# Mixer layer norm: per-batch row statistics moved from the Vector engine to the Scalar engine, computed as accumulated sums in two passes

A Trainium2 kernel in raw Bass, reviewed for correctness before it was run.

## The reference

~~~python
import numpy as np
import jax
import jax.numpy as jnp
def _softmax(x, axis=-1):
    return jax.nn.softmax(x, axis=axis)
def _gelu(x):
    return jax.nn.gelu(x, approximate=True)
def _silu(x):
    return jax.nn.silu(x)
def _sigmoid(x):
    return jax.nn.sigmoid(x)
def _layernorm(x, axis=-1, eps=1e-05):
    m = jnp.mean(x, axis=axis, keepdims=True)
    v = jnp.var(x, axis=axis, keepdims=True)
    return (x - m) / jnp.sqrt(v + eps)
def _scatter_add(tgt, idx, src, axis=0):
    return tgt.at[idx].add(src)
def _segment_sum(src, seg, n):
    return jax.ops.segment_sum(src, seg, n)
kernel_name = 'mk_macaron_d1_jaxref_r4_932f1e'
def setup_inputs(seed: int=0):
    np.random.seed(seed)
    _w = jnp.asarray
    def _L0_attn_setup():
        import jax, jax.numpy as jnp
        from jax import lax
        import numpy as np
        INPUT_DIM, STATE_DIM, CONV_K, EXPAND = (256, 16, 4, 2)
        INNER = INPUT_DIM * EXPAND
        BATCH, SEQ = (2, 512)
        key = jax.random.key(seed)
        ks = jax.random.split(key, 6)
        x = jax.random.normal(ks[0], (BATCH, SEQ, INPUT_DIM), jnp.float32)
        W_in = jax.random.normal(ks[1], (2 * INNER, INPUT_DIM), jnp.float32) * 0.02
        conv_w = jax.random.normal(ks[2], (INNER, 1, CONV_K), jnp.float32) * 0.1
        conv_b = jnp.zeros((INNER,), jnp.float32)
        A_log = jax.random.normal(ks[3], (INNER, STATE_DIM), jnp.float32)
        D = jnp.ones((INNER,), jnp.float32)
        W_out = jax.random.normal(ks[4], (INPUT_DIM, INNER), jnp.float32) * 0.02
        return {'x': x, 'W_in': W_in, 'conv_w': conv_w, 'conv_b': conv_b, 'A_log': A_log, 'D': D, 'W_out': W_out}
    _L0_attn_in = _L0_attn_setup()
    def _L0_ffn_setup():
        import jax, jax.numpy as jnp
        import numpy as np
        SINKHORN_ITERS = 8
        TEMPERATURE = 1.0
        EPS = 1e-06
        def sinkhorn(t):
            t = jnp.log(jnp.clip(t, EPS)) / TEMPERATURE
            for _ in range(SINKHORN_ITERS):
                t = t - jax.nn.logsumexp(t, axis=-2, keepdims=True)
                t = t - jax.nn.logsumexp(t, axis=-1, keepdims=True)
            return jnp.exp(t)
        key = jax.random.key(seed)
        k1, k2, k3 = jax.random.split(key, 3)
        B, N, D, E = (4, 1024, 256, 8)
        x = jax.random.normal(k1, (B, N, D), dtype=jnp.float32)
        gate_w = jax.random.normal(k2, (D, E), dtype=jnp.float32) * D ** (-0.5)
        experts = jax.random.normal(k3, (E, D, D), dtype=jnp.float32) * D ** (-0.5)
        return {'x': x, 'gate_w': gate_w, 'experts': experts}
    _L0_ffn_in = _L0_ffn_setup()
    _d = {'L0_attn_x': _L0_attn_in['x'], 'L0_attn_W_in': _L0_attn_in['W_in'], 'L0_attn_conv_w': _L0_attn_in['conv_w'], 'L0_attn_conv_b': _L0_attn_in['conv_b'], 'L0_attn_A_log': _L0_attn_in['A_log'], 'L0_attn_D': _L0_attn_in['D'], 'L0_attn_W_out': _L0_attn_in['W_out'], 'L0_ffn_gate_w': _L0_ffn_in['gate_w'], 'L0_ffn_experts': _L0_ffn_in['experts']}
    _x0 = _d['L0_attn_x']
    _d['L0_attn_x'] = jax.random.normal(jax.random.fold_in(jax.random.key(seed), 1), (8, 2048, 256), dtype=_x0.dtype)
    del _x0
    return _d
def reference(L0_attn_x, L0_attn_W_in, L0_attn_conv_w, L0_attn_conv_b, L0_attn_A_log, L0_attn_D, L0_attn_W_out, L0_ffn_gate_w, L0_ffn_experts):
    def _L0_attn_ref(x, W_in, conv_w, conv_b, A_log, D, W_out):
        import jax, jax.numpy as jnp
        from jax import lax
        import numpy as np
        INPUT_DIM, STATE_DIM, CONV_K, EXPAND = (256, 16, 4, 2)
        INNER = INPUT_DIM * EXPAND
        BATCH, SEQ = (2, 512)
        b, s, _ = x.shape
        inner = W_in.shape[0] // 2
        K = conv_w.shape[-1]
        state = A_log.shape[1]
        xr = x @ W_in.T
        x_ssm, res = (xr[..., :inner], xr[..., inner:])
        xc = jnp.transpose(x_ssm, (0, 2, 1))
        xc = jnp.pad(xc, ((0, 0), (0, 0), (K - 1, 0)))
        xc = lax.conv_general_dilated(xc, conv_w, (1,), 'VALID', feature_group_count=inner, dimension_numbers=('NCH', 'OIH', 'NCH'))
        x_conv = jax.nn.silu(jnp.transpose(xc, (0, 2, 1)) + conv_b)
        delta = jax.nn.softplus(x_conv)
        A = -jnp.exp(A_log)
        A_d = jnp.exp(delta[..., None] * A)
        Bx = x_conv * x_conv
        def step(h, inp):
            a_t, bx_t, c_t = inp
            h = a_t * h + bx_t[..., None]
            y = c_t * jnp.sum(h, axis=-1)
            return (h, y)
        h0 = jnp.zeros((b, inner, state), x.dtype)
        _, ys = lax.scan(step, h0, (jnp.moveaxis(A_d, 1, 0), jnp.moveaxis(Bx, 1, 0), jnp.moveaxis(x_conv, 1, 0)))
        y_ssm = jnp.moveaxis(ys, 0, 1)
        y = y_ssm * jax.nn.silu(res) + D * x_conv
        return y @ W_out.T
    def _L0_ffn_ref(x, gate_w, experts):
        import jax, jax.numpy as jnp
        import numpy as np
        SINKHORN_ITERS = 8
        TEMPERATURE = 1.0
        EPS = 1e-06
        def sinkhorn(t):
            t = jnp.log(jnp.clip(t, EPS)) / TEMPERATURE
            for _ in range(SINKHORN_ITERS):
                t = t - jax.nn.logsumexp(t, axis=-2, keepdims=True)
                t = t - jax.nn.logsumexp(t, axis=-1, keepdims=True)
            return jnp.exp(t)
        B, N, D = x.shape
        E = gate_w.shape[-1]
        M = N // E
        gate_logits = jnp.einsum('bnd,de->bne', x, gate_w)
        competitive_gates = sinkhorn(gate_logits)
        vals, idx = jax.lax.top_k(jnp.swapaxes(competitive_gates, -1, -2), M)
        gate_values = jnp.swapaxes(vals, -1, -2)
        routed_indices = jnp.swapaxes(idx, -1, -2)
        b_idx = jnp.arange(B)[:, None, None]
        routed = x[b_idx, routed_indices]
        routed = jnp.transpose(routed, (2, 0, 1, 3))
        outputs = jnp.einsum('ebmd,edf->ebmf', routed, experts)
        outputs = outputs * jnp.transpose(gate_values, (2, 0, 1))[..., None]
        vals_bmed = jnp.transpose(outputs, (1, 2, 0, 3))
        routed_back = jnp.zeros_like(x).at[b_idx, routed_indices].set(vals_bmed)
        return routed_back
    x = L0_attn_x
    x = x + 0.5 * _L0_ffn_ref(_layernorm(x, axis=-1), L0_ffn_gate_w, L0_ffn_experts)
    x = x + _L0_attn_ref(_layernorm(x, axis=-1), L0_attn_W_in, L0_attn_conv_w, L0_attn_conv_b, L0_attn_A_log, L0_attn_D, L0_attn_W_out)
    x = x + 0.5 * _L0_ffn_ref(_layernorm(x, axis=-1), L0_ffn_gate_w, L0_ffn_experts)
    return x
_drawn_inputs = setup_inputs
def setup_inputs(seed=0):
    import zlib
    import numpy as np
    out = dict(_drawn_inputs(seed))
    spreads = {'L0_attn_conv_b': (0.0, 0.1), 'L0_attn_D': (1.0, 0.592)}
    factors = {'L0_attn_A_log': 7.58}
    for name, (base, spread) in spreads.items():
        noise = np.random.default_rng([zlib.crc32(name.encode()), seed]).standard_normal(out[name].shape)
        drawn = base * np.exp(spread * noise) if base else spread * noise
        out[name] = jnp.asarray(drawn.astype(out[name].dtype))
    for name, factor in factors.items():
        out[name] = (out[name] * factor).astype(out[name].dtype)
    return out
~~~

## The kernel before

This version passed the check below.

Parts that the change does not touch are left out, as marked.

~~~python
from contextlib import ExitStack
import numpy as np
import concourse.bass as bass
from concourse import mybir
ALU = mybir.AluOpType
ACT = mybir.ActivationFunctionType
F32 = mybir.dt.float32
BF16 = mybir.dt.bfloat16
I32 = mybir.dt.int32
U32 = mybir.dt.uint32
AX = mybir.AxisListType
P = 128
NB = 8
NT = 2048
D = 256
KD = D // P
T = NT // P
E = 8
M = NT // E
NH = M // P
SL = E * NH
R = NB * E
YR = E * (M + 1)
ITERS = 8
INNER = 512
J = INNER // P
N = 16
KC = 4
CH = 512
C = NT // CH
LN_EPS = 1e-5
CLIP = 1e-6
# ... lines 33 to 36 left out
def constants(nc, g, w, ctx):
    def sb(name, shape, dt=F32):
        return ctx.enter_context(nc.sbuf_tensor(name, shape, dt))
# ... lines 40 to 55 left out
    g.passed_dve, g.passed_pool, g.passed_sp = (
        ctx.enter_context(nc.semaphore(n)) for n in ("passed_dve", "passed_pool", "passed_sp"))
    g.loaded, g.gate_loaded = (ctx.enter_context(nc.semaphore(n)) for n in ("weights_loaded", "gate_loaded"))
    with ExitStack() as c2:
        zrow = c2.enter_context(nc.sbuf_tensor("zero_row", [E, D], F32))
        zeroed = ctx.enter_context(nc.semaphore("zeroed"))
        a_loaded = ctx.enter_context(nc.semaphore("a_log_loaded"))
        a_exp = ctx.enter_context(nc.semaphore("a_exp_done"))
        zero_stored = ctx.enter_context(nc.semaphore("zero_rows_stored"))
# ... lines 65 to 90 left out
        def _(act):
            act.wait_ge(a_loaded, 16)
            flat = g.neg_a[:].rearrange("p j n -> p (j n)")
            nc.scalar.activation(flat, flat, ACT.Exp).then_inc(a_exp, 1)
            act.wait_ge(a_exp, 1)
            nc.scalar.mul(flat, flat, -1.0)
def route(nc, g, x, tag):
    x_in = x.rearrange("b (p t) d -> b p t d", t=T)
    xn_out = g.normed.rearrange("(b p t) d -> b p t d", p=P, t=T)
    with ExitStack() as ctx:
        held = nc.snapshot_sems()
        rows = ctx.enter_context(nc.sbuf_tensor(f"gate_rows_{tag}", [P, NT // 2], F32))
# ... lines 103 to 108 left out
def gates_stage(nc, g, x_in, xn_out, rows, tag, ctx):
    def sb(name, shape, dt=F32):
        return ctx.enter_context(nc.sbuf_tensor(f"{name}_{tag}", shape, dt))
    def sem(name):
        return nc.alloc_semaphore(f"{name}_{tag}")
    U = 4
    NB4 = 4
    G2 = T // 2
    LAG = 2
    PARTS = 4
    TP = T // PARTS
# ... lines 120 to 129 left out
    ps_turn = [ctx.enter_context(nc.psum_tensor(f"ps_turn{i}_{tag}", [P, CH], F32)) for i in range(NB4)]
    ps_logit = [ctx.enter_context(nc.psum_tensor(f"ps_logit{i}_{tag}", [P, CH], F32)) for i in range(C)]
# ... lines 132 to 134 left out
    H = 2
    HB = NB // H
# ... lines 137 to 169 left out
    def _(sp):
        for i in range(PARTS):
            sp.dma_start(rows_[0][:, i * TP:(i + 1) * TP, :], x_in[0][:, i * TP:(i + 1) * TP, :]).then_inc(first_in[i], 16)
        for b in range(1, U):
            sp.dma_start(rows_[b][:], x_in[b]).then_inc(row_in[b], 16)
        if tag == "in":
            w = g.weights
# ... lines 177 to 181 left out
        for b in range(NB):
            sp.wait_ge(normed, (b + 1) * T)
            sp.dma_start(xn_out[b], rows_[b % U][:]).then_inc(row_out[b % U], 16)
            if b >= 1 and b - 1 + U < NB:
                sp.wait_ge(row_out[(b - 1) % U], ((b - 1) // U + 1) * 16)
                sp.dma_start(rows_[(b - 1) % U][:], x_in[b - 1 + U]).then_inc(row_in[(b - 1) % U], 16)
        for u in range(U):
            sp.wait_ge(row_out[u], 16 * NB // U)
# ... lines 190 to 195 left out
    def _(dve):
        def copy(b, i):
            dve.wait_ge(turns_done, b * G2 + i + 1)
            dve.wait_ge(logits_done, count(b * G2 + i - NB4 + 1))
            nc.vector.tensor_copy(turned[i % NB4][:].rearrange("p k t n -> p (k t n)"),
                                  ps_turn[i % NB4][:]).then_inc(turned_copied[0], 1)
        def scales(b):
            dve.wait_ge(std_done, b + 1)
            nc.vector.reciprocal(rstd[:, :, b], std[b % 2][:]).then_inc(rstd_done, 1)
            dve.wait_ge(rstd_done, b + 1)
            nc.vector.scalar_tensor_tensor(shift[b % 2][:], moments[b % 2][:, :, 0], -1.0, rstd[:, :, b],
                                           ALU.mult, ALU.mult).then_inc(shift_done, 1)
        nc.vector.memset(eps[:], LN_EPS).then_inc(eps_set, 1)
        for h in range(H):
            nc.vector.memset(r[:, :, h * HB:(h + 1) * HB], 1.0).then_inc(r_done[h], 1)
# ... lines 211 to 214 left out
        for k in range(KD):
            nc.vector.scalar_tensor_tensor(wide[:, k, R - E:R], ps_turn[NB4 - 1][:, 0:E], -1.0 / D, g.gate_w[:, k, :],
                                           ALU.mult, ALU.add).then_inc(wide_set, 1)
        for b in range(NB):
            for t in range(T):
                if t == 0 or (b == 0 and t % TP == 0):
                    dve.wait_ge(*landed(b, t))
                if t == 0 and b >= 2:
                    dve.wait_ge(moments_done, (b - 1) * T)
                nc.vector.bn_stats(stats[b % 2][:, t, :], rows_[b % U][:, t, :]).then_inc(stats_done, 1)
                if b and t == TP:
                    scales(b - 1)
                if t % 4 == 3:
                    copy(b, t // 4 * 2)
            dve.wait_ge(stats_done, (b + 1) * T)
            if b >= 2:
                dve.wait_ge(normed, (b - 1) * T)
            dve.sem_inc(g.passed_dve, 1)
            for t in range(T):
                nc.vector.bn_aggr(moments[b % 2][:, t, :], stats[b % 2][:, t, :]).then_inc(moments_done, 1)
        scales(NB - 1)
        for c in range(0, C, 2):
# ... lines 237 to 241 left out
        for h in range(2):
            s = slice(h * half, (h + 1) * half)
            dve.wait_ge(logits_turned, (h + 1) * T // 2)
            nc.vector.tensor_tensor(flat[:, s, :], ps_turn[h][:].rearrange("p (q e) -> p q e", e=E),
                                    scale[:, s].unsqueeze(2).to_broadcast([P, half, E]), ALU.mult).then_inc(scaled, 1)
        dve.wait_ge(scaled, 2)
        flat = probs[:].rearrange("p t b e -> p (t b e)")
        nc.vector.tensor_scalar(flat, flat, CLIP, None, ALU.max).then_inc(probs_ready, 1)
        def scale_of_experts(h, i):
# ... lines 251 to 253 left out
            nc.vector.tensor_tensor(expert_scale[h][:].rearrange("q b e -> q (b e)"), inverse[h][:],
                                    own[:].rearrange("q b e -> q (b e)"), ALU.mult).then_inc(expert_done[h], 1)
        def sums_of_tokens(h, i):
            part = slice(h * HB, (h + 1) * HB)
# ... lines 258 to 289 left out
    def _(act):
        def copy(b, i):
            act.wait_ge(turns_done, b * G2 + i + 1)
            act.wait_ge(logits_done, count(b * G2 + i - NB4 + 1))
            nc.scalar.copy(turned[i % NB4][:].rearrange("p k t n -> p (k t n)"),
                           ps_turn[i % NB4][:]).then_inc(turned_copied[1], 1)
        def deviation(b):
            act.wait_ge(moments_done, (b + 1) * T)
            nc.scalar.activation(std[b % 2][:], moments[b % 2][:, :, 1], ACT.Sqrt, bias=eps[:, 0:1]).then_inc(std_done, 1)
        def normalise(b, t):
            if t == 0:
                act.wait_ge(shift_done, b + 1)
                act.wait_ge(turns_done, (b + 1) * G2)
            nc.scalar.activation(rows_[b % U][:, t, :], rows_[b % U][:, t, :], ACT.Identity,
                                 bias=shift[b % 2][:, t:t + 1], scale=rstd[:, t, b:b + 1]).then_inc(normed, 1)
        act.wait_ge(eps_set, 1)
        for b in range(NB):
# ... lines 307 to 384 left out
def top_stage(nc, g, rows, tag, ctx):
    def sb(name, shape, dt=F32):
        return ctx.enter_context(nc.sbuf_tensor(f"{name}_{tag}", shape, dt))
    def sem(name):
        return nc.alloc_semaphore(f"{name}_{tag}")
# ... lines 390 to 396 left out
    ps_half = ctx.enter_context(nc.psum_tensor(f"ps_half_{tag}", [P, 2 * NH * P], F32))
# ... lines 398 to 403 left out
    ps_t = ctx.enter_context(nc.psum_tensor(f"ps_t_{tag}", [P, CH], F32))
    ps_v = ctx.enter_context(nc.psum_tensor(f"ps_v_{tag}", [P, CH], F32))
# ... lines 406 to 409 left out
    ps_mirror = ctx.enter_context(nc.psum_tensor(f"ps_mirror_{tag}", [P, 2 * M], F32))
    FINAL = (M.bit_length() - 1) % 2
# ... lines 412 to 528 left out
class RankTable:
    NU, GQ = 4, 8
    GROUPS = R * NH // 8
# ... lines 532 to 569 left out
def rank_tokens(nc, g, dve, k):
    dve.wait_ge(k.part_used, R * NH)
    for half in range(2):
        rows = slice(half * (R // 2), (half + 1) * (R // 2))
        ranks = k.ps[half][:].rearrange("p (r t) -> p r t", t=T)
        nc.vector.scalar_tensor_tensor(k.key[:, rows, :], ranks, float(E),
                                       g.expert_of[:, rows].unsqueeze(2).to_broadcast([P, R // 2, T]), ALU.mult, ALU.add
                                       ).then_inc(k.key_step, 1)
    for half in range(2):
        rows = slice(half * (R // 2), (half + 1) * (R // 2))
        ranks = k.ps[half][:].rearrange("p (r t) -> p r t", t=T)
        dve.wait_ge(k.key_step, half + 1)
        nc.vector.scalar_tensor_tensor(k.key[:, rows, :], ranks, 0.0, k.key[:, rows, :], ALU.is_gt, ALU.mult
                                       ).then_inc(k.key_step, 1)
    dve.wait_ge(k.key_step, 4)
# ... lines 585 to 587 left out
def mixer(nc, g, x, ctx):
    def sb(name, shape, dt=F32):
        return ctx.enter_context(nc.sbuf_tensor(name, shape, dt))
    def sem(name):
        return nc.alloc_semaphore(name)
    def ps(name):
        return ctx.enter_context(nc.psum_tensor(name, [P, CH], F32))
    TH = T // 2
    NF, NC = 3, 4
    NS, NX, NY, NOUT = 6, 3, 2, 2
    LEAD = 7
    SKIP = 36
    FFN, FIRST_FFN = 41, 0
    FILL, READ, PICK = FFN, FFN + 7, FFN - 0
    SET = 35
    EARLY = (J * N - READ + 1) // 2 - 1
    BACK = 15
    JOIN = (BACK + TH + 1, BACK + T + 1)
    STATS = (27, 36)
    COPY_OUT, ADD_OUT = (9, 11, 12, 16, 17, 19, 22, 24), (7, 11, 13, 15, 15, 19, 23, 25)
    PUT_OUT = (1, 3, 5, 9, 11, 13, 15, 17)
    BEGIN = (7, 8, 8, 8)
    GATE, COMBINE = (3, 3, 4, 4), (6, 4, 6, 4)
    SILU = {9: ((0,), 1), 25: ((), 2), 35: ((1,), None), 40: ((2,), 3), 58: ((3,), 4)}
    STEP = {9: 1, 27: 2, 43: 3, 59: 4}
    SQUARE = 12
    SCALE = (29, 38)
    TURN = {31: (0, 1), 33: (2, 3), 37: (4, 5), 39: (6, 7)}
    TURNED = {36: (0, 1), 41: (2, 3), 43: (4, 5), 45: (6, 7)}
# ... lines 617 to 622 left out
    drive = [sb(f"drive{i}", [P, NT]) for i in range(2)]
    x1 = sb("x1", [P, T, D])
    x1t = sb("x1t", [P, KD, NT])
    rows_out = [sb(f"rows_out{i}", [P, 2, D]) for i in range(NOUT)]
    END = NB - 1
    END_PUT = {55: (0, 1, 2), 57: (3, 4), 59: (5, 6), 61: (7,)}
    END_COPY = {59: (0, 1), 61: (2,), 62: (3,), 63: (4, 5, 6, 7)}
    END_ADD = {61: 0, 63: 1}
    picked = [sb(f"picked{i}", [P, D]) for i in range(NX)]
    picked_t = [sb(f"picked_t{i}", [P, KD, P]) for i in range(2)]
    routed = [sb(f"routed{i}", [P, D]) for i in range(NY)]
    expert = [sb(f"expert{i}", [P, KD, D]) for i in range(2)]
    slot_now = sb("slot_now", [P, SL], I32)
    gate_now = sb("gate_now", [P, SL])
    row_now = sb("row_now", [P, T], I32)
    stats = sb("m_stats", [P, T, 6])
    moments = sb("m_moments", [P, T, 2])
    rstd = sb("m_rstd", [P, T])
    shift = sb("m_shift", [P, T])
    eps = sb("m_eps", [P, 1])
    ps_states = ctx.enter_context(nc.psum_tensor("ps_states", [P, NT], F32))
    ps_sum = [ps_states[:, c * CH:(c + 1) * CH] for c in range(C)]
    ps_proj = [ps(f"ps_proj{i}") for i in range(2)]
    def out_bank(r, last):
        return ps_rows[1 - r % 2 if last else 1]
    ps_rows = [ps(f"ps_rows{i}") for i in range(2)]
    decay_ready = sem("decay_ready")
    state_ready = sem("state_ready")
    pair_added = [sem(f"pair_added{i}") for i in range(NC)]
    pair_used, sum_opened, sum_begun = sem("pair_used"), sem("sum_opened"), sem("sum_begun")
    setup = sem("m_setup")
    ssm_done, ssm_copied, conv_done, conv_copied = (sem(n) for n in ("ssm_done", "ssm_copied", "conv_done", "conv_copied"))
# ... lines 655 to 664 left out
    early_x_in = [sem(f"early_x_in{i}") for i in range(2)]
    early_pick_in = [sem(f"early_pick_in{i}") for i in range(SL // 2)]
    early_back_in = [sem(f"early_back_in{i}") for i in range(T // 2)]
    early_normed = [sem(n) for n in ("early_normed_act", "early_normed_dve")]
    early_copied = [sem(n) for n in ("early_copied_act", "early_copied_dve")]
    routed_out = [sem(f"routed_out{i}") for i in range(NY)]
    back_in = [sem(f"back_in{i}") for i in range(2)]
    x_in = [sem(f"m_x_in{i}") for i in range(2)]
    x1_stored = [sem(f"x1_stored{i}") for i in range(2)]
    stats_done, moments_done, log_done, rstd_done, shift_done, normed, x1_turned, x1t_copied = (
        sem(n) for n in ("m_stats_done", "m_moments_done", "m_log_var_done", "m_rstd_done", "m_shift_done",
                         "m_normed", "x1_turned", "x1t_copied"))
    x2_added = [sem(f"x2_added{i}") for i in range(NOUT)]
    end_done, end_copied, end_summed, end_out = (sem(n) for n in ("end_done", "end_copied", "end_summed", "end_out"))
    end_added = [sem(f"end_added{i}") for i in range(2)]
    x_v = x.rearrange("b (p t) d -> b p t d", t=T)
    x2_v = g.x2.rearrange("b (p t) d -> b p t d", t=T)
    routed_v = g.routed[0].rearrange("(m e) d -> e m d", e=E)
    G2 = T // 2
    def early(first, s):
        return state[first + s // TH][:, s % TH * D:(s % TH + 1) * D]
    def early_expert(e):
        return xc[e // 4][:, e % 4 * KD * D:(e % 4 + 1) * KD * D].rearrange("p (k d) -> p k d", k=KD)
    table = RankTable(ints=[drive[1][:, i * P:(i + 1) * P].bitcast(I32) for i in range(2)],
                      floats=[drive[1][:, (2 + i) * P:(3 + i) * P] for i in range(2)],
# ... lines 690 to 694 left out
    PICKED, ROUTED, BROUGHT, NORMED = 0, 2, 4, 0
    ON_ACT = T - 4
    AHEAD = 6
    GROUP = (0, 0, 1, 2, 3, 4, 6)
    none = g.ones[0:1, :].bitcast(BF16)
    GO = G2 // 1
    x1_half = [x1[:, i * TH:(i + 1) * TH, :].rearrange("p t d -> p (t d)") for i in range(2)]
    xc_now = [x1_half[1], xc[3][:], xc[2][:], xc[3][:]]
    y_now = [xc[0][:], res[1][:], xc[2][:], xc[1][:]]
    gate_of = [res[0], res[1], res[0], xc[1]]
    WHEN = {
# ... lines 706 to 748 left out
    def end_rows(k):
        if k < G2:
            return x1[:, 2 * k:2 * k + 2, :].rearrange("p t d -> p (t d)")
        r = k - G2
        return delta[r // 4][:, r % 4 * 2 * D:(r % 4 + 1) * 2 * D]
# ... lines 754 to 774 left out
    def _(sp):
# ... lines 776 to 786 left out
        def store_x1(nb):
            for i in range(2):
                sp.wait_ge(x_in[i], nb * 16)
                sp.dma_start(x2_v[bass.ds(nb, 1), :, i * TH:(i + 1) * TH, :].rearrange("a p t d -> p (a t) d"),
                             x1[:, i * TH:(i + 1) * TH, :]).then_inc(x1_stored[i], 16)
        def body(b, first, more, last):
            if first:
# ... lines 794 to 805 left out
            if more:
                for i in range(2):
                    sp.wait_ge(x_in[i], (b + 1) * 16)
                    sp.sem_inc(g.passed_sp, 1)
                for s in range(EARLY):
# ... lines 811 to 813 left out
        for i in range(2):
            sp.dma_start(x1[:, i * TH:(i + 1) * TH, :], x_v[0, :, i * TH:(i + 1) * TH, :]).then_inc(early_x_in[i], 16)
        for s in range(SL):
            e, h = s // NH, s % NH
            sp.wait_ge(routed_scaled, s + 1)
            sp.dma_start(routed_v[e, 1 + h * P:1 + (h + 1) * P, :], early(ROUTED, s)).then_inc(routed_out[s % NY], 16)
        for i in range(2):
            sp.wait_ge(x1_joined, (i + 1) * TH)
            sp.dma_start(x2_v[0, :, i * TH:(i + 1) * TH, :], x1[:, i * TH:(i + 1) * TH, :]).then_inc(x1_stored[i], 16)
        batches(sp, body)
        for i in range(NOUT):
            sp.wait_ge(x2_added[i], (NB - 1) * 16 * (GO // NOUT))
        sp.wait_ge(end_out, 4 * 16)
    @block.gpsimd
    def _(pool):
# ... lines 829 to 851 left out
        def add_x(nb, i):
            pool.wait_ge(back_in[i], nb * 16 * TH)
            pool.sem_inc(g.passed_pool, 1)
            nc.gpsimd.dma_start(out=x1[:, i * TH:(i + 1) * TH, :],
                                in_=x_v[bass.ds(nb, 1), :, i * TH:(i + 1) * TH, :].rearrange("a p t d -> p (a t) d"),
                                accum_op=ALU.add).then_inc(x_in[i], 16)
        def add_result(b, i):
            if i == 0:
                for half in range(2):
                    pool.wait_ge(x1_stored[half], (b + 1) * 16)
            pool.wait_ge(out_copied, b * G2 + (i + 1) * 1)
            pool.sem_inc(g.passed_pool, 1)
            nc.gpsimd.dma_start(out=x2_v[bass.ds(b, 1), :, 2 * i:2 * i + 2, :].rearrange("a p t d -> p (a t) d"),
                                in_=rows_out[i % NOUT][:], accum_op=ALU.add).then_inc(x2_added[i % NOUT], 16)
        def add_first_units(i):
            pool.wait_ge(x1_stored[0], NB * 16)
            pool.wait_ge(x1_stored[1], NB * 16)
            pool.wait_ge(end_copied, (i + 1) * G2 // 2)
            pool.sem_inc(g.passed_pool, 1)
            nc.gpsimd.dma_start(out=x2_v[END, :, i * TH:(i + 1) * TH, :], in_=x1[:, i * TH:(i + 1) * TH, :],
                                accum_op=ALU.add).then_inc(end_added[i], 16)
        def add_last_unit(i):
# ... lines 874 to 935 left out
    @block.vector
    def _(dve):
        def set_slots(nb):
            for i in range(NX):
                dve.wait_ge(picked_in[i], (nb - 1) * 16 * len(range(i, SL, NX)))
            nc.vector.tensor_copy(slot_now[:], g.slot_token[:, bass.ds(nb, 1), :].rearrange("p a s -> p (a s)")).then_inc(now_set, 1)
            dve.wait_ge(routed_scaled, nb * SL)
            nc.vector.tensor_copy(gate_now[:], g.slot_gate[:, bass.ds(nb, 1), :].rearrange("p a s -> p (a s)")).then_inc(now_set, 1)
        def set_rows(nb):
            for i in range(2):
                dve.wait_ge(back_in[i], (nb - 1) * 16 * TH)
            nc.vector.tensor_copy(row_now[:], g.token_row[:, bass.ds(nb, 1), :].rearrange("p a s -> p (a s)")).then_inc(rows_set, 1)
        def measure(nb, t):
            if t % TH == 0:
                dve.wait_ge(x_in[t // TH], nb * 16)
            nc.vector.bn_stats(stats[:, t, :], x1[:, t, :]).then_inc(stats_done, 1)
        def aggregate(nb, i):
            dve.wait_ge(stats_done, nb * T + (i + 1) * TH)
            dve.sem_inc(g.passed_dve, 1)
            for t in range(i * TH, (i + 1) * TH):
                nc.vector.bn_aggr(moments[:, t, :], stats[:, t, :]).then_inc(moments_done, 1)
        def scales(nb, i):
            half = slice(i * TH, (i + 1) * TH)
            dve.wait_ge(rstd_done, 2 * nb + i + 1)
            dve.wait_ge(moments_done, nb * T + (i + 1) * TH)
            nc.vector.scalar_tensor_tensor(shift[:, half], moments[:, half, 0], -1.0, rstd[:, half], ALU.mult, ALU.mult
                                           ).then_inc(shift_done, 1)
        def gate(b, j):
            u = b * J + j
            last = isinstance(b, int) and u == NB * J - 1
            if not last:
                dve.wait_ge(pair_used, sums_taken(b, (j + 1) * (N // 2) - 1))
            dve.wait_ge(res_gated, u + 1)
            if not last:
                nc.vector.tensor_tensor(gate_of[j][:], ps_states[:], gate_of[j][:], ALU.mult).then_inc(gated, C)
            for c in range(C if last else 0):
                dve.wait_ge(end_summed, c + 1)
                s = slice(c * CH, (c + 1) * CH)
                nc.vector.tensor_tensor(gate_of[j][:, s], ps_sum[c][:], gate_of[j][:, s], ALU.mult).then_inc(gated, 1)
        def combine(b, j):
            u = b * J + j
            dve.wait_ge(gated, (u + 1) * C)
            if j == 0:
                dve.wait_ge(out_done, b * G2)
            nc.vector.scalar_tensor_tensor(y_now[j], gate_of[j][:], g.skip[:, j:j + 1], xc_now[j], ALU.add, ALU.mult
                                           ).then_inc(y_done, 1)
        def finish(b, q):
# ... lines 983 to 986 left out
        def body(b, first, more, last):
            if not last:
                set_rows(b + 1)
            for j in range(J):
                for n in range(N):
# ... lines 992 to 995 left out
                    nc.vector.tensor_tensor_scan(state[held(q)][:], state[held(q)][:], drive[j % 2][:], 0.0,
                                                 ALU.mult, ALU.add).then_inc(state_ready, 1)
                    if not first:
                        finish(b - 1, q)
                    if j and n == GATE[j - 1]:
                        gate(b, j - 1)
                    if j and n == COMBINE[j - 1]:
                        combine(b, j - 1)
                    if last:
                        continue
                    if more and q == SET:
                        set_slots(b + 2)
                    for i in range(2):
                        for t in range(TH):
                            if q == STATS[i] + t // 4:
                                measure(b + 1, i * TH + t)
                        if q == SCALE[i]:
                            aggregate(b + 1, i)
                        if q == SCALE[i] + 2:
                            scales(b + 1, i)
        split_tokens(nc, g, dve, table)
        for i in range(table.GROUPS):
            spread_parts(nc, g, dve, table, i)
        rank_tokens(nc, g, dve, table)
        dve.wait_ge(table.ranked, 1)
        nc.vector.memset(conv_in[:, 0:KC - 1], 0.0).then_inc(setup, 1)
        nc.vector.memset(eps[:], LN_EPS).then_inc(setup, 1)
        for j in range(J):
            for k in range(KC):
                nc.vector.tensor_scalar(tap[:, j * KC + k, :], g.ident[:], g.conv_w[:, j, k:k + 1], None, ALU.mult
                                        ).then_inc(setup, 1)
        def join(p):
# ... lines 1028 to 1030 left out
            dve.wait_ge(early_back_in[p], 2 * 16)
            rows = x1[:, 2 * p:2 * p + 2, :].rearrange("p t d -> p (t d)")
            at = 2 * p % TH * D
            nc.vector.tensor_tensor(rows, rows, state[BROUGHT + i][:, at:at + 2 * D], ALU.add).then_inc(x1_joined, 2)
        def measure_pair(p):
            dve.wait_ge(x1_joined, 2 * p + 2)
            for t in (2 * p, 2 * p + 1):
                nc.vector.bn_stats(stats[:, t, :], x1[:, t, :]).then_inc(stats_done, 1)
        def copy_early(i):
            dve.wait_ge(x1_turned, i + 1)
            nc.vector.tensor_copy(x1t[:].rearrange("p k (n t) -> p t k n", t=T)[:, 2 * i:2 * i + 2],
                                  ps_rows[i % 2][:].rearrange("p (t k n) -> p t k n", t=2, k=KD)).then_inc(early_copied[1], 1)
        for p in range(G2):
            join(p)
            measure_pair(p)
            if p == G2 // 2 - 1:
                aggregate(0, 0)
            if p == G2 // 2:
                scales(0, 0)
            if p == G2 // 2 + 2:
                copy_early(1)
        aggregate(0, 1)
        copy_early(3)
        scales(0, 1)
        dve.wait_ge(shift_done, 2)
        for t in range(ON_ACT, T):
            nc.vector.tensor_scalar(early(NORMED, t), x1[:, t, :], rstd[:, t:t + 1], shift[:, t:t + 1], ALU.mult, ALU.add
                                    ).then_inc(early_normed[1], 1)
        copy_early(5)
        copy_early(7)
        set_slots(1)
        dve.wait_ge(soft_done, 1)
        nc.vector.tensor_tensor(delta[0][:], delta[0][:], xc_now[0], ALU.add).then_inc(early_step, 1)
        batches(dve, body)
        for q in range(COMBINE[J - 1] + 1):
            finish(NB - 1, q)
    @block.scalar
    def _(act):
        def read_bank(nb, s):
            act.wait_ge(pick_turned, nb * SL + min(s + 1, SL))
            act.wait_ge(expert_done, nb * SL + s)
            if s < SL:
                nc.scalar.copy(picked_t[s % 2][:].rearrange("p k n -> p (k n)"), ps_rows[0][:, 0:KD * P]
                               ).then_inc(pick_copied, 1)
            if s == 1:
                act.wait_ge(now_set, nb * 2)
            if s:
                act.wait_ge(routed_out[(s - 1) % NY], (nb * (SL // NY) + (s - 1) // NY) * 16)
                nc.scalar.activation(routed[(s - 1) % NY][:], ps_rows[0][:, CH - D:CH], ACT.Identity,
                                     scale=gate_now[:, s - 1:s]).then_inc(routed_scaled, 1)
        def deviation(nb, i):
            half = slice(i * TH, (i + 1) * TH)
            act.wait_ge(moments_done, nb * T + (i + 1) * TH)
            act.wait_ge(normed, count((nb - 2) * T + (i + 1) * TH))
            nc.scalar.activation(rstd[:, half], moments[:, half, 1], ACT.Ln, bias=eps[:, 0:1]).then_inc(log_done, 1)
            act.wait_ge(log_done, 2 * nb + i + 1)
            nc.scalar.activation(rstd[:, half], rstd[:, half], ACT.Exp, scale=-0.5).then_inc(rstd_done, 1)
        def normalise(nb, t):
            if t % TH == 0:
                act.wait_ge(shift_done, 2 * nb + t // TH + 1)
                act.wait_ge(x1_stored[t // TH], (nb + 1) * 16)
            nc.scalar.activation(x1[:, t, :], x1[:, t, :], ACT.Identity, bias=shift[:, t:t + 1], scale=rstd[:, t:t + 1]
                                 ).then_inc(normed, 1)
        def copy_turned(nb, i):
            act.wait_ge(x1_turned, nb * G2 + i + 1)
            nc.scalar.copy(x1t[:].rearrange("p k (n t) -> p t k n", t=T)[:, 2 * i:2 * i + 2],
                           ps_rows[i % 2][:].rearrange("p (t k n) -> p t k n", t=2, k=KD)).then_inc(x1t_copied, 1)
        def copy_ssm(b, j, c):
# ... lines 1099 to 1109 left out
        def copy_out(b, r, last):
            act.wait_ge(out_done, b * G2 + r + 1)
            if r % 1 == 0:
                act.wait_ge(x2_added[r // 1 % NOUT], (b * (GO // NOUT) + r // 1 // NOUT) * 16)
            nc.scalar.copy(rows_out[r // 1 % NOUT][:, r % 1 * 2:r % 1 * 2 + 2, :].rearrange("p t d -> p (t d)"),
                           out_bank(r, last)[:]).then_inc(out_copied, 1)
        def copy_end(k):
# ... lines 1117 to 1136 left out
        def activate(b, j):
# ... lines 1138 to 1145 left out
            else:
                act.wait_ge(x1_turned, (b + 1) * G2)
            nc.scalar.activation(xc_now[j], delta[j % 2][:], ACT.Silu, bias=g.conv_b[:, j:j + 1]).then_inc(xc_done, 1)
        def soft_exp(b, j):
            u = b * J + j
            act.wait_ge(xc_done, u)
            nc.scalar.activation(delta[j % 2][:], xc_now[j], ACT.Exp, scale=-1.0).then_inc(soft_step, 1)
        def soft_log(b, j):
            u = b * J + j
            act.wait_ge(soft_step, u + 1)
            nc.scalar.activation(delta[j % 2][:], delta[j % 2][:], ACT.Ln, bias=1.0).then_inc(soft_done, 1)
        def square(b, j):
            u = b * J + j
# ... lines 1159 to 1161 left out
        def decay(b, q, first):
# ... lines 1163 to 1170 left out
            elif not first:
                act.wait_ge(*pair_landed(b - 1, (before + J * N) // 2))
            nc.scalar.activation(state[held(q)][:], delta[j % 2][:], ACT.Exp, scale=g.neg_a[:, j, n:n + 1]
                                 ).then_inc(decay_ready, 1)
        def both_tables():
            nc.scalar.preload_act_table_set("natural_log_exp_and_others")
        def body(b, first, more, last):
            for j in range(J):
                for n in range(N):
# ... lines 1180 to 1185 left out
                    if n == BEGIN[j] and (j or not first):
                        begin_sum(b, j)
                    for chunk in projections(b, q, last):
                        {"ssm": copy_ssm, "conv": copy_conv, "res": copy_res}[chunk[0]](*chunk[1:])
                    for r in range(G2):
                        if not first and q == COPY_OUT[r]:
                            copy_out(b - 1, r, False)
                    item = at_slot(q, READ, SL + 1, first, more, last)
                    if item:
                        read_bank(b + item[0], item[1])
                    if not last:
                        for i in range(2):
                            if q == SCALE[i] + 3:
                                deviation(b + 1, i)
                            for t in range(TH):
                                if q == SCALE[i] + 4 + t // 4:
                                    normalise(b + 1, i * TH + t)
                        for i in TURNED.get(q, ()):
                            copy_turned(b + 1, i)
                    gates, unit = SILU.get(q, ((), None))
                    for gated_unit in gates:
                        gate_res(b, gated_unit)
                    if unit and not (last and unit == J):
                        activate(b + unit // J, unit % J)
                    if q in SILU:
# ... lines 1211 to 1217 left out
        for s in range(SL + 1):
# ... lines 1219 to 1223 left out
            if s:
                act.wait_ge(expert_done, s)
                nc.scalar.activation(early(ROUTED, s - 1), ps_sum[2 + (s - 1) % 2][:, 0:D], ACT.Identity,
                                     scale=g.slot_gate[:, 0, s - 1:s]).then_inc(routed_scaled, 1)
        act.wait_ge(setup, 2 + J * KC)
        both_tables()
        def normalise_early(t):
            nc.scalar.activation(early(NORMED, t), x1[:, t, :], ACT.Identity, bias=shift[:, t:t + 1], scale=rstd[:, t:t + 1]
                                 ).then_inc(early_normed[0], 1)
        def copy_early(i):
            act.wait_ge(x1_turned, i + 1)
            nc.scalar.copy(x1t[:].rearrange("p k (n t) -> p t k n", t=T)[:, 2 * i:2 * i + 2],
                           ps_rows[i % 2][:].rearrange("p (t k n) -> p t k n", t=2, k=KD)).then_inc(early_copied[0], 1)
        deviation(0, 0)
        act.wait_ge(shift_done, 1)
        for t in range(TH):
            normalise_early(t)
        copy_early(0)
        copy_early(2)
        deviation(0, 1)
        act.wait_ge(shift_done, 2)
        for t in range(TH, ON_ACT):
            normalise_early(t)
        copy_early(4)
        copy_early(6)
        def chunk_read(branch, _, unit, c):
            {"ssm": copy_ssm, "conv": copy_conv, "res": copy_res}[branch](0, unit, c)
        last_conv = opening.index(("conv", 1, 0, C - 1))
        for branch, _, unit, c in opening[:last_conv + 1]:
            if branch == "conv":
                if c == 0:
                    act.wait_ge(x1_turned, G2)
                    act.wait_ge(x1_stored[1], 16)
                act.wait_ge(conv_done, c + 1)
                nc.scalar.activation(xc_now[0][:, c * CH:(c + 1) * CH], ps_proj[c % 2][:], ACT.Silu, bias=g.conv_b[:, 0:1]
                                     ).then_inc(conv_copied, 1)
            else:
# ... lines 1261 to 1279 left out
    def _(pe):
# ... lines 1281 to 1299 left out
        def turn_x1(nb, i):
# ... lines 1301 to 1307 left out
            for t in (2 * i, 2 * i + 1):
                for k in range(KD):
                    c = (t % 2) * KD + k
                    mm = nc.tensor.transpose(ps_rows[i % 2][:, c * P:(c + 1) * P], x1[:, t, k * P:(k + 1) * P], g.ident[:])
            mm.then_inc(x1_turned, 1)
        def project(bank, col, c):
# ... lines 1314 to 1462 left out
def ffn(nc, g, x, out, ctx):
    def sb(name, shape, dt=F32):
        return ctx.enter_context(nc.sbuf_tensor(name, shape, dt))
    def sem(name):
        return ctx.enter_context(nc.semaphore(name))
    def ps(name):
        return ctx.enter_context(nc.psum_tensor(name, [P, CH], F32))
    NX = NY = NK = 8
    NT4 = 4
    BRING, JOIN, LOAD = SL + 6, SL + 10, 3
    RANKED = 11
# ... lines 1474 to 1509 left out
    def _(sp):
        def load_x(b):
            sp.dma_start(total[b % 2][:], x_v[b]).then_inc(x_in[b % 2], 16)
        def turn(b):
            for s in range(SL):
# ... lines 1515 to 1559 left out
    def _(dve):
# ... lines 1561 to 1570 left out
        def turn(b):
            for s in range(SL):
# ... lines 1573 to 1586 left out
                if there(m):
                    if t == 0:
                        dve.wait_ge(x_in[m % 2], (m // 2 + 1) * 16)
                    dve.wait_ge(back_in[t % NK], (m * (T // NK) + t // NK + 1) * 16)
                    nc.vector.tensor_tensor(total[m % 2][:, t, :], total[m % 2][:, t, :], back[t % NK][:], ALU.add
# ... lines 1592 to 1598 left out
    def _(act):
        def slots(b):
            for s in range(SL):
                act.wait_ge(product, b * SL + s + 1)
                act.wait_ge(routed_out[s % NY], (b * (SL // NY) + s // NY) * 16)
                nc.scalar.activation(routed[s % NY][:], ps_out[s % NT4][:, 0:D], ACT.Identity,
                                     scale=g.slot_gate[:, bass.ds(b, 1), s:s + 1].rearrange("p a s -> p (a s)")).then_inc(scaled, 1)
        slots(0)
        with act.Fori(1, NB) as b:
# ... lines 1608 to 1653 left out
def kernel(L0_attn_x, L0_attn_W_in, L0_attn_conv_w, L0_attn_conv_b, L0_attn_A_log, L0_attn_D, L0_attn_W_out,
# ... lines 1655 to 1659 left out
    def given(name, a):
        a = np.ascontiguousarray(a)
        arrays[name] = a
        return nc.dram_tensor(name, a.shape, mybir.dt.from_np(a.dtype), kind="ExternalInput").ap()
# ... lines 1664 to 1673 left out
    w.out = nc.dram_tensor("out", (NB, NT, D), F32, kind="ExternalOutput").ap()
    g.normed = nc.dram_tensor("normed_rows", (NB * NT, D), F32).ap()
    g.routed = [nc.dram_tensor(f"routed_rows{i}", (YR, D), F32).ap() for i in range(NB)]
    g.x2 = nc.dram_tensor("x2_rows", (NB, NT, D), F32).ap()
# ... lines 1678 to 1681 left out
~~~

## The change

The change relieves the Vector engine inside the mixer's batch loop. It drops `bn_stats` and `bn_aggr` for batches 1 to 7. The Scalar engine now sums each row of `x1` with an Identity activation and `accum_out`, scales the sum to a negative mean, and sums the squared deviations with a Square activation. Ln and Exp then give the reciprocal deviation as before, and the Vector engine only forms `shift`. The first batch keeps the old path under `_early` names. Existing tiles hold the sums, and an idle row of `rows_out` takes the discarded elementwise results.

~~~diff
--- before.py
+++ after.py
@@ -638,8 +638,10 @@
     stats = sb("m_stats", [P, T, 6])
     moments = sb("m_moments", [P, T, 2])
     rstd = sb("m_rstd", [P, T])
     shift = sb("m_shift", [P, T])
+    row_sum, neg_mean, spread_sum = stats[:, :, 0], moments[:, :, 0], moments[:, :, 1]
+    passed_row = rows_out[NOUT - 1][:, 0, :]
     eps = sb("m_eps", [P, 1])
     ps_states = ctx.enter_context(nc.psum_tensor("ps_states", [P, NT], F32))
     ps_sum = [ps_states[:, c * CH:(c + 1) * CH] for c in range(C)]
     ps_proj = [ps(f"ps_proj{i}") for i in range(2)]
@@ -673,8 +675,9 @@
     x1_stored = [sem(f"x1_stored{i}") for i in range(2)]
     stats_done, moments_done, log_done, rstd_done, shift_done, normed, x1_turned, x1t_copied = (
         sem(n) for n in ("m_stats_done", "m_moments_done", "m_log_var_done", "m_rstd_done", "m_shift_done",
                          "m_normed", "x1_turned", "x1t_copied"))
+    rows_summed, mean_done, spread_done = (sem(n) for n in ("m_rows_summed", "m_mean_done", "m_spread_done"))
     x2_added = [sem(f"x2_added{i}") for i in range(NOUT)]
     end_done, end_copied, end_summed, end_out = (sem(n) for n in ("end_done", "end_copied", "end_summed", "end_out"))
     end_added = [sem(f"end_added{i}") for i in range(2)]
     x_v = x.rearrange("b (p t) d -> b p t d", t=T)
@@ -944,23 +947,23 @@
         def set_rows(nb):
             for i in range(2):
                 dve.wait_ge(back_in[i], (nb - 1) * 16 * TH)
             nc.vector.tensor_copy(row_now[:], g.token_row[:, bass.ds(nb, 1), :].rearrange("p a s -> p (a s)")).then_inc(rows_set, 1)
-        def measure(nb, t):
-            if t % TH == 0:
-                dve.wait_ge(x_in[t // TH], nb * 16)
-            nc.vector.bn_stats(stats[:, t, :], x1[:, t, :]).then_inc(stats_done, 1)
-        def aggregate(nb, i):
-            dve.wait_ge(stats_done, nb * T + (i + 1) * TH)
+        def aggregate_early(i):
+            dve.wait_ge(stats_done, (i + 1) * TH)
             dve.sem_inc(g.passed_dve, 1)
             for t in range(i * TH, (i + 1) * TH):
                 nc.vector.bn_aggr(moments[:, t, :], stats[:, t, :]).then_inc(moments_done, 1)
+        def scales_early(i):
+            half = slice(i * TH, (i + 1) * TH)
+            dve.wait_ge(rstd_done, i + 1)
+            dve.wait_ge(moments_done, (i + 1) * TH)
+            nc.vector.scalar_tensor_tensor(shift[:, half], moments[:, half, 0], -1.0, rstd[:, half], ALU.mult, ALU.mult
+                                           ).then_inc(shift_done, 1)
         def scales(nb, i):
             half = slice(i * TH, (i + 1) * TH)
             dve.wait_ge(rstd_done, 2 * nb + i + 1)
-            dve.wait_ge(moments_done, nb * T + (i + 1) * TH)
-            nc.vector.scalar_tensor_tensor(shift[:, half], moments[:, half, 0], -1.0, rstd[:, half], ALU.mult, ALU.mult
-                                           ).then_inc(shift_done, 1)
+            nc.vector.tensor_tensor(shift[:, half], neg_mean[:, half], rstd[:, half], ALU.mult).then_inc(shift_done, 1)
         def gate(b, j):
             u = b * J + j
             last = isinstance(b, int) and u == NB * J - 1
             if not last:
@@ -1005,13 +1008,8 @@
                         continue
                     if more and q == SET:
                         set_slots(b + 2)
                     for i in range(2):
-                        for t in range(TH):
-                            if q == STATS[i] + t // 4:
-                                measure(b + 1, i * TH + t)
-                        if q == SCALE[i]:
-                            aggregate(b + 1, i)
                         if q == SCALE[i] + 2:
                             scales(b + 1, i)
         split_tokens(nc, g, dve, table)
         for i in range(table.GROUPS):
@@ -1043,16 +1041,16 @@
         for p in range(G2):
             join(p)
             measure_pair(p)
             if p == G2 // 2 - 1:
-                aggregate(0, 0)
+                aggregate_early(0)
             if p == G2 // 2:
-                scales(0, 0)
+                scales_early(0)
             if p == G2 // 2 + 2:
                 copy_early(1)
-        aggregate(0, 1)
+        aggregate_early(1)
         copy_early(3)
-        scales(0, 1)
+        scales_early(1)
         dve.wait_ge(shift_done, 2)
         for t in range(ON_ACT, T):
             nc.vector.tensor_scalar(early(NORMED, t), x1[:, t, :], rstd[:, t:t + 1], shift[:, t:t + 1], ALU.mult, ALU.add
                                     ).then_inc(early_normed[1], 1)
@@ -1077,14 +1075,36 @@
             if s:
                 act.wait_ge(routed_out[(s - 1) % NY], (nb * (SL // NY) + (s - 1) // NY) * 16)
                 nc.scalar.activation(routed[(s - 1) % NY][:], ps_rows[0][:, CH - D:CH], ACT.Identity,
                                      scale=gate_now[:, s - 1:s]).then_inc(routed_scaled, 1)
+        def sum_row(nb, t):
+            if t % TH == 0:
+                act.wait_ge(x_in[t // TH], nb * 16)
+                act.wait_ge(x2_added[NOUT - 1], (nb - 1) * (GO // NOUT) * 16)
+            nc.scalar.activation(passed_row, x1[:, t, :], ACT.Identity, accum_out=row_sum[:, t:t + 1]
+                                 ).then_inc(rows_summed, 1)
+        def mean_of_rows(nb, i):
+            half = slice(i * TH, (i + 1) * TH)
+            act.wait_ge(rows_summed, (nb - 1) * T + (i + 1) * TH)
+            act.wait_ge(shift_done, 2 * nb + i - 1)
+            nc.scalar.mul(neg_mean[:, half], row_sum[:, half], -1.0 / D).then_inc(mean_done, 1)
+        def sum_spread(nb, t):
+            if t % TH == 0:
+                act.wait_ge(mean_done, 2 * (nb - 1) + t // TH + 1)
+            nc.scalar.activation(passed_row, x1[:, t, :], ACT.Square, bias=neg_mean[:, t:t + 1],
+                                 accum_out=spread_sum[:, t:t + 1]).then_inc(spread_done, 1)
         def deviation(nb, i):
             half = slice(i * TH, (i + 1) * TH)
-            act.wait_ge(moments_done, nb * T + (i + 1) * TH)
+            act.wait_ge(spread_done, (nb - 1) * T + (i + 1) * TH)
             act.wait_ge(normed, count((nb - 2) * T + (i + 1) * TH))
+            nc.scalar.activation(rstd[:, half], spread_sum[:, half], ACT.Ln, bias=eps[:, 0:1], scale=1.0 / D).then_inc(log_done, 1)
+            act.wait_ge(log_done, 2 * nb + i + 1)
+            nc.scalar.activation(rstd[:, half], rstd[:, half], ACT.Exp, scale=-0.5).then_inc(rstd_done, 1)
+        def deviation_early(i):
+            half = slice(i * TH, (i + 1) * TH)
+            act.wait_ge(moments_done, (i + 1) * TH)
             nc.scalar.activation(rstd[:, half], moments[:, half, 1], ACT.Ln, bias=eps[:, 0:1]).then_inc(log_done, 1)
-            act.wait_ge(log_done, 2 * nb + i + 1)
+            act.wait_ge(log_done, i + 1)
             nc.scalar.activation(rstd[:, half], rstd[:, half], ACT.Exp, scale=-0.5).then_inc(rstd_done, 1)
         def normalise(nb, t):
             if t % TH == 0:
                 act.wait_ge(shift_done, 2 * nb + t // TH + 1)
@@ -1194,9 +1214,17 @@
                     if item:
                         read_bank(b + item[0], item[1])
                     if not last:
                         for i in range(2):
-                            if q == SCALE[i] + 3:
+                            for t in range(TH):
+                                if q == STATS[i] + t // 4:
+                                    sum_row(b + 1, i * TH + t)
+                            if q == STATS[i] + 2:
+                                mean_of_rows(b + 1, i)
+                            for t in range(TH):
+                                if q == STATS[i] + 2 + t // 4:
+                                    sum_spread(b + 1, i * TH + t)
+                            if q == STATS[i] + 3:
                                 deviation(b + 1, i)
                             for t in range(TH):
                                 if q == SCALE[i] + 4 + t // 4:
                                     normalise(b + 1, i * TH + t)
@@ -1233,15 +1261,15 @@
         def copy_early(i):
             act.wait_ge(x1_turned, i + 1)
             nc.scalar.copy(x1t[:].rearrange("p k (n t) -> p t k n", t=T)[:, 2 * i:2 * i + 2],
                            ps_rows[i % 2][:].rearrange("p (t k n) -> p t k n", t=2, k=KD)).then_inc(early_copied[0], 1)
-        deviation(0, 0)
+        deviation_early(0)
         act.wait_ge(shift_done, 1)
         for t in range(TH):
             normalise_early(t)
         copy_early(0)
         copy_early(2)
-        deviation(0, 1)
+        deviation_early(1)
         act.wait_ge(shift_done, 2)
         for t in range(TH, ON_ACT):
             normalise_early(t)
         copy_early(4)
~~~

## The check

The check is the build for the chip, then a run in the instruction-level simulator with its race detector on. The run must end, and the outputs must be finite and agree with the reference within bounds. The ways it can end:

A. it passes
B. a data race: two accesses to the same memory (SBUF, PSUM or DRAM) that nothing orders, a PSUM bank conflict among them
C. a semaphore race: a wait that different increments can meet, or an increment or clear that is not ordered with a wait and can change what the wait sees
D. deadlock or hang: instructions wait on each other for ever, whether the build finds the cycle, the simulator stops, or the run times out
E. NaN or inf turns up in an output or on the way
F. wrong values: finite, but they differ from the reference by more than the check allows
G. a read of memory that was never written or still holds another tile's data, or an access out of bounds
H. the build refuses the kernel: no space, an operand or instruction that the hardware rules do not allow, or a check of the builder such as low-precision accumulation
I. the chip stops the program with an error

## The review, before the run

**Scratch row `passed_row` (`rows_out[1][:, 0, :]`).**
- The previous user is `copy_out(b-1, r)` for odd r, the last at q=24. The accumulating DMA of `add_result` reads it and increments `x2_added[1]`.
- `sum_row` runs from q=27 in body b with nb=b+1 and waits for `(nb - 1) * (GO // NOUT) * 16` = 64b. That is exactly four DMAs per finished batch. For b=0 it is zero, which is right because no output has been copied yet.
- The next `copy_out` into this tile is at q=11 of the following body. It comes after `deviation`, which waits for `spread_done`, so all scratch writes have completed.
- Within a group of eight, consecutive activations write the same row with no wait between them. This is write-after-write on one strict-FIFO engine, and nothing reads the row. It closes only if program order counts as ordering for such writes. The old code is careful about same-engine hazards: `dve.wait_ge(moments_done, (b - 1) * T)` guards a pure DVE reuse. This place deserves the least trust.

**`row_sum` (column 0 of `stats`).**
- The early `bn_aggr` reads on DVE precede it, because ACT waited for `moments_done` up to 16 in `deviation_early`.
- `mean_of_rows` waits for `rows_summed` at `(nb - 1) * T + (i + 1) * TH`, which is 8 and 16 for nb=1. Each `sum_row` increments once, so the counts match.
- Reuse in the next batch follows the `mean_done` wait in `sum_spread`.

**`neg_mean` (`moments[:, :, 0]`).**
- Its DVE reader is `scales`. Before overwriting, ACT waits for `shift_done >= 2 * nb + i - 1`. For nb=1 that is 1 and 2, the two early scales. For nb=2 it is 3 and 4, the two scales of batch 1.
- DVE reads the new value after `rstd_done`. The chain is Exp, `log_done`, Ln, `spread_done`, then `mean_done`.

**`spread_sum` (`moments[:, :, 1]`).** Ln reads it after `spread_done`. The `log_done` wait orders that read before the next overwrite.

**`rstd` and `shift`.**
- The wait on `normed` is kept, so the previous batch has finished with `rstd` and `shift`.
- For nb=1, the early DVE `tensor_scalar` reads of `rstd[:, 12:16]` used to be covered by `moments_done`. They are now covered by ACT's `act.wait_ge(x1_turned, G2)`, since the transposes consume those rows.
- `log_done`, `rstd_done` and `shift_done` start at 2 after the early path, which agrees with `2 * nb + i + 1`.

**`x1`.** Both reads follow `x_in[t // TH] >= nb * 16`. The in-place `normalise` waits for `shift_done`, which follows all spread reads of that half.

**Order inside the ACT body.** Half 0 sums at q=27 and 28, takes the mean and first spreads at 29, then the rest and the deviation at 30. DVE scales at 31 and normalisation starts at 33. Half 1 follows at 36 to 39, 40 and 42. Each consumer is emitted after its producer.

**Deadlock.**
- ACT now blocks at q=27 on `x_in[0]` and the last `x2_added`. Pool issues these at slots 24 and 25, and the final output copy is at ACT q=24.
- At q=36 ACT needs pool slot 32.
- No visible dependency of those DMAs reaches a later ACT instruction. The remaining risk is in the omitted pool and PE schedule.
- The last body skips this work, and no visible steady-state wait on `moments_done` or `stats_done` remains.

**Numerics and operands.**
- The two-pass variance is stable, and `scale=1.0 / D` with `bias=eps` gives ln(var + eps).
- All tiles are F32. `passed_row` and `x1[:, t, :]` are both [128, 256]. The [P,1] bias and accumulator slices are legal strided views.
- The ScalarE page of the Trainium skill says an ACTIVATE can give an accumulator output and lists Identity and Square among ordinary functions.

No SBUF is added. Three new semaphores are unlikely to reach the limit.

The scratch row is the one real doubt. Its writes are in order on one engine and its content is never consumed, so a pass is more likely than a reported race.

A 0.56, B 0.27, C 0.02, D 0.05, E 0.01, F 0.04, G 0.01, H 0.03, I 0.01

Forecast: A

## The result

The version failed with a data race.

~~~text
RaceCondition: Single-core race (core 0)
WRITE(rows_out1) without proper synchronization with prior op WRITE(rows_out1) which is Activation instruction #335, but this WRITE is only synchronized with Activation instructions through #330.
Prior Instruction I-5237 : ACT Activation wait:S[x2_added1]>=0 out=[dt.float32@rows_out1_set:[[512, 128], [1, 256]], dt.float32@m_stats_set:[[96, 128], [6, 1]]] in=[dt.float32@x1_set:[[4096, 128], [1, 256]], 0, 1, 0] func=ActivationFunctionType.Identity  update:S[m_rows_summed]++1
Current Instruction I-5238 : ACT Activation out=[dt.float32@rows_out1_set:[[512, 128], [1, 256]], dt.float32@m_stats_set+6:[[96, 128], [6, 1]]] in=[dt.float32@x1_set+256:[[4096, 128], [1, 256]], 0, 1, 0] func=ActivationFunctionType.Identity  update:S[m_rows_summed]++1
~~~

## The repair

A later version passed the same check. Against the failing version:

~~~diff
--- before.py
+++ after.py
@@ -634,19 +634,19 @@
     expert = [sb(f"expert{i}", [P, KD, D]) for i in range(2)]
     slot_now = sb("slot_now", [P, SL], I32)
     gate_now = sb("gate_now", [P, SL])
     row_now = sb("row_now", [P, T], I32)
     stats = sb("m_stats", [P, T, 6])
     moments = sb("m_moments", [P, T, 2])
     rstd = sb("m_rstd", [P, T])
     shift = sb("m_shift", [P, T])
     row_sum, neg_mean, spread_sum = stats[:, :, 0], moments[:, :, 0], moments[:, :, 1]
-    passed_row = rows_out[NOUT - 1][:, 0, :]
+    passed_row = [rows_out[i // 2][:, i % 2, :] for i in range(2 * NOUT)]
     eps = sb("m_eps", [P, 1])
     ps_states = ctx.enter_context(nc.psum_tensor("ps_states", [P, NT], F32))
     ps_sum = [ps_states[:, c * CH:(c + 1) * CH] for c in range(C)]
     ps_proj = [ps(f"ps_proj{i}") for i in range(2)]
     def out_bank(r, last):
         return ps_rows[1 - r % 2 if last else 1]
     ps_rows = [ps(f"ps_rows{i}") for i in range(2)]
     decay_ready = sem("decay_ready")
     state_ready = sem("state_ready")
@@ -1073,30 +1073,35 @@
             if s == 1:
                 act.wait_ge(now_set, nb * 2)
             if s:
                 act.wait_ge(routed_out[(s - 1) % NY], (nb * (SL // NY) + (s - 1) // NY) * 16)
                 nc.scalar.activation(routed[(s - 1) % NY][:], ps_rows[0][:, CH - D:CH], ACT.Identity,
                                      scale=gate_now[:, s - 1:s]).then_inc(routed_scaled, 1)
         def sum_row(nb, t):
             if t % TH == 0:
                 act.wait_ge(x_in[t // TH], nb * 16)
-                act.wait_ge(x2_added[NOUT - 1], (nb - 1) * (GO // NOUT) * 16)
-            nc.scalar.activation(passed_row, x1[:, t, :], ACT.Identity, accum_out=row_sum[:, t:t + 1]
+                for k in range(NOUT):
+                    act.wait_ge(x2_added[k], (nb - 1) * (GO // NOUT) * 16)
+            if t % TH >= 2 * NOUT:
+                act.wait_ge(rows_summed, (nb - 1) * T + t - 2 * NOUT + 1)
+            nc.scalar.activation(passed_row[t % (2 * NOUT)], x1[:, t, :], ACT.Identity, accum_out=row_sum[:, t:t + 1]
                                  ).then_inc(rows_summed, 1)
         def mean_of_rows(nb, i):
             half = slice(i * TH, (i + 1) * TH)
             act.wait_ge(rows_summed, (nb - 1) * T + (i + 1) * TH)
             act.wait_ge(shift_done, 2 * nb + i - 1)
             nc.scalar.mul(neg_mean[:, half], row_sum[:, half], -1.0 / D).then_inc(mean_done, 1)
         def sum_spread(nb, t):
             if t % TH == 0:
                 act.wait_ge(mean_done, 2 * (nb - 1) + t // TH + 1)
-            nc.scalar.activation(passed_row, x1[:, t, :], ACT.Square, bias=neg_mean[:, t:t + 1],
+            if t % TH >= 2 * NOUT:
+                act.wait_ge(spread_done, (nb - 1) * T + t - 2 * NOUT + 1)
+            nc.scalar.activation(passed_row[t % (2 * NOUT)], x1[:, t, :], ACT.Square, bias=neg_mean[:, t:t + 1],
                                  accum_out=spread_sum[:, t:t + 1]).then_inc(spread_done, 1)
         def deviation(nb, i):
             half = slice(i * TH, (i + 1) * TH)
             act.wait_ge(spread_done, (nb - 1) * T + (i + 1) * TH)
             act.wait_ge(normed, count((nb - 2) * T + (i + 1) * TH))
             nc.scalar.activation(rstd[:, half], spread_sum[:, half], ACT.Ln, bias=eps[:, 0:1], scale=1.0 / D).then_inc(log_done, 1)
             act.wait_ge(log_done, 2 * nb + i + 1)
             nc.scalar.activation(rstd[:, half], rstd[:, half], ACT.Exp, scale=-0.5).then_inc(rstd_done, 1)
         def deviation_early(i):
~~~

## Which parts matter

Each of these was run through the same check:

- only the part of the repair at lines 1082 to 1083 (from `act.wait_ge(x2_added[NOUT - 1], (nb - 1) * (GO // NOUT) * 16)`) of the failing version: was refused by the build ("AssertionError: activation partition size mismatch: AP[0] has 256 partitions, AP[1] has 128 partitions /   line 1307, in _: batches(act, body) /   line 763, in batches: body(0, True, True, False)")
- only the part of the repair at lines 1093 to 1093 (from `nc.scalar.activation(passed_row, x1[:, t, :], ACT.Square, bias=neg_mea`) of the failing version: was refused by the build ("AssertionError: activation partition size mismatch: AP[0] has 256 partitions, AP[1] has 128 partitions /   line 1306, in _: batches(act, body) /   line 763, in batches: body(0, True, True, False)")
- the repair without its part at lines 643 to 643 (from `passed_row = rows_out[NOUT - 1][:, 0, :]`) of the failing version: was refused by the build ("AssertionError: activation partition size mismatch: AP[0] has 256 partitions, AP[1] has 128 partitions /   line 1309, in _: batches(act, body) /   line 763, in batches: body(0, True, True, False)")

## Why

**The fault.** Every discarded elementwise result goes to one row:

`passed_row = rows_out[NOUT - 1][:, 0, :]`

`sum_row` writes it as the output of `nc.scalar.activation(passed_row, x1[:, t, :], ACT.Identity, accum_out=row_sum[:, t:t + 1]`. It waits only under `if t % TH == 0:`. The other seven rows of a half overwrite the scratch with no wait on the write before.

**How the message arises.**
- The printed wait `S[x2_added1]>=0` is `(nb - 1) * (GO // NOUT) * 16` with nb=1, so this is body b=0.
- The inputs are `x1_set` at offsets 0 and 256, and D is 256, so they are t=0 and t=1. The `m_stats_set` offsets 0 and 6 agree.
- Both are emitted at q=27, because `STATS[0]` is 27 and `t // 4` is 0. They are adjacent, I-5237 and I-5238.
- Both outputs are the same 256 elements per partition of `rows_out1`.
- The waits at t=0 stand before its own write, so they cannot show that it has finished. I-5238 has no wait at all, so Activation is known complete only through #330, and the prior write is #335.

The checker does not count program order on the Scalar engine as ordering between two writes. The `accum_out` columns differ and are not part of the conflict.

`sum_spread` has the same shape: it waits on `mean_done` at t=0 and t=8 and then writes the same row eight times. The run stopped at the first race, so no report shows this second place.

**The repair.** `passed_row` becomes four rows, two in each `rows_out` tile, chosen by `t % (2 * NOUT)`. Within a half, rows 0 to 3 use different memory. From the fifth row on there is a wait.
- In `sum_row`, t=4 waits for `rows_summed >= (nb - 1) * T + 1`, which means row 0 of the batch is finished, the previous user of slot 0. With nb=1, at t=7 the value is 4, which means row 3. In the second half t=12 waits for 9, which means row 8.
- `sum_spread` does the same with `spread_done`.

The joints between phases were already ordered. `mean_of_rows` waits for all sums of the half before the squares, and `deviation` waits for all squares before the scratch is used again.

The loop over `x2_added[k]` is not for the reported pair. It is there because the scratch now also covers `rows_out[0]`, which the accumulating DMAs of `add_result` read.

**Cure or silence.** The repair orders each reuse of a row by the earlier writer's completion, so the race is really removed. Since no reader in the code shown takes the scratch data, it changes no value.

**What the runs do not settle.** All three part-runs ended in a build refusal, `activation partition size mismatch`. In all three `passed_row` is still the one plain access pattern, and at least one write indexes it with `t % (2 * NOUT)`, which leaves an output of 256 partitions against an input of 128. They show that the indexed writes need the list, and nothing about which wait is needed.

A smaller repair should be possible: keep one row, let each `sum_row` after the first of a half wait for the previous `rows_summed`, and let each `sum_spread` wait for the previous `spread_done` (not run). It would serialise the activations, and four rows let up to four proceed before a wait.

The repaired version passed with the mean, spread and deviation counts unchanged, so those parts of the change met the check.

## On a chip

Probably only the checker objects: no code shown reads what these writes leave in the scratch row, and the next `copy_out` into it comes after `deviation` has waited for `spread_done`, so the order of these dead writes changes no result. The Trainium skill (ScalarE: Activation LUTs) says back-to-back ACTIVATEs overlap, so two such writes may be in flight together, but no chip run is shown.

## The review in hindsight

The review found the exact place and named it as least trusted, then forecast a pass with B at 0.27. The step that went wrong is "Its writes are in order on one engine and its content is never consumed, so a pass is more likely than a reported race." Having named the condition, it took it as more likely than not that issue order on one engine satisfies the race detector, and that dead data is exempt. Neither was checked.

The check is about two accesses that nothing orders, and a write over a write is such a pair whether or not anyone reads the bytes. The kernel itself pointed the other way. `act.wait_ge(log_done, 2 * nb + i + 1)` stands between a write of `rstd` and its read by the next activation on the same engine, and `dve.wait_ge(moments_done, (b - 1) * T)` guards a write after a read wholly within the Vector engine. The review cited the second line and still discounted it.

Asking of t=1 "which wait after t=0's write covers it?" gives none, since the only waits are under `if t % TH == 0:`. The counts, deadlock and numerics sections raised nothing that the repaired version's pass contradicts.

## What to carry to other kernels

When a Scalar or Vector engine instruction needs an output that is thrown away, treat that output as a real buffer: each reuse must be covered by a wait that shows the previous writer complete, or an explicit drain, even on the same engine and even if nobody reads it. For every unrolled Scalar or Vector engine loop that writes one fixed address, look at the second trip and name the wait or explicit drain that covers the first. Rotating over several scratch rows keeps overlap, but each added row must also be ordered after that memory's earlier user, if it has one.
